# Reordering of head sums, next-tile grids and exponentials around the paired GELUs in the product-key phase

A Trainium2 kernel in raw Bass, reviewed for correctness before it was run.

## The reference

~~~python
import numpy as np
import jax
import jax.numpy as jnp
def _softmax(x, axis=-1):
    return jax.nn.softmax(x, axis=axis)
def _gelu(x):
    return jax.nn.gelu(x, approximate=True)
def _silu(x):
    return jax.nn.silu(x)
def _sigmoid(x):
    return jax.nn.sigmoid(x)
def _layernorm(x, axis=-1, eps=1e-05):
    m = jnp.mean(x, axis=axis, keepdims=True)
    v = jnp.var(x, axis=axis, keepdims=True)
    return (x - m) / jnp.sqrt(v + eps)
def _scatter_add(tgt, idx, src, axis=0):
    return tgt.at[idx].add(src)
def _segment_sum(src, seg, n):
    return jax.ops.segment_sum(src, seg, n)
kernel_name = 'mk_seq_postln_d1_jaxref_r8_00c926'
def setup_inputs(seed: int=0):
    np.random.seed(seed)
    _w = jnp.asarray
    def _L0_attn_setup():
        import jax, jax.numpy as jnp
        import numpy as np
        H = 16
        W = 32
        D_MODEL = 128
        D_FF = 512
        EPS = 1e-05
        def _layernorm(x, g, b):
            mu = jnp.mean(x, axis=-1, keepdims=True)
            var = jnp.mean(jnp.square(x - mu), axis=-1, keepdims=True)
            return (x - mu) * jax.lax.rsqrt(var + EPS) * g + b
        def _sliding_attn(q, k, v, w):
            B, Hh, S, d = q.shape
            nc = S // w
            qc = q.reshape(B, Hh, nc, w, d)
            kp = jnp.pad(k, ((0, 0), (0, 0), (w, w), (0, 0)))
            vp = jnp.pad(v, ((0, 0), (0, 0), (w, w), (0, 0)))
            idx = (jnp.arange(nc) * w)[:, None] + jnp.arange(3 * w)[None, :]
            kc = kp[:, :, idx, :]
            vc = vp[:, :, idx, :]
            scores = jnp.einsum('bhcqd,bhckd->bhcqk', qc, kc)
            q_pos = jnp.arange(nc)[:, None, None] * w + jnp.arange(w)[None, :, None]
            k_pos = jnp.arange(nc)[:, None, None] * w - w + jnp.arange(3 * w)[None, None, :]
            rel = k_pos - q_pos
            valid = (jnp.abs(rel) <= w) & (k_pos >= 0) & (k_pos < S)
            scores = jnp.where(valid[None, None], scores, jnp.float32(-1000000000.0))
            p = jax.nn.softmax(scores, axis=-1)
            out = jnp.einsum('bhcqk,bhckd->bhcqd', p, vc)
            return out.reshape(B, Hh, S, d)
        key = jax.random.key(seed)
        ks = jax.random.split(key, 8)
        B, S = (2, 512)
        src = jax.random.normal(ks[0], (B, S, D_MODEL), dtype=jnp.float32)
        ln1_g = jnp.ones((D_MODEL,), jnp.float32)
        ln1_b = jnp.zeros((D_MODEL,), jnp.float32)
        ln2_g = jnp.ones((D_MODEL,), jnp.float32)
        ln2_b = jnp.zeros((D_MODEL,), jnp.float32)
        W1 = jax.random.normal(ks[1], (D_MODEL, D_FF), jnp.float32) * 0.02
        b1 = jnp.zeros((D_FF,), jnp.float32)
        W2 = jax.random.normal(ks[2], (D_FF, D_MODEL), jnp.float32) * 0.02
        b2 = jnp.zeros((D_MODEL,), jnp.float32)
        return {'src': src, 'ln1_g': ln1_g, 'ln1_b': ln1_b, 'ln2_g': ln2_g, 'ln2_b': ln2_b, 'W1': W1, 'b1': b1, 'W2': W2, 'b2': b2}
    _L0_attn_in = _L0_attn_setup()
    def _L0_ffn_setup():
        import jax, jax.numpy as jnp
        import numpy as np
        H = 8
        KD = 128
        TOPK = 8
        NUM_KEYS = 32
        N_EXPERTS = NUM_KEYS * NUM_KEYS
        N_DIM = 128
        BN_EPS = 1e-05
        def gelu_new(x):
            c = jnp.sqrt(jnp.asarray(2.0 / jnp.pi, x.dtype))
            return 0.5 * x * (1.0 + jnp.tanh(c * (x + 0.044715 * x * x * x)))
        key = jax.random.key(seed)
        ks = jax.random.split(key, 5)
        b, s = (2, 128)
        x = jax.random.normal(ks[0], (b, s, N_DIM), dtype=jnp.float32)
        w_q = jax.random.normal(ks[1], (N_DIM, 2 * H * KD), dtype=jnp.float32) * 0.02
        bn_gamma = jnp.ones((2 * H * KD,), dtype=jnp.float32)
        bn_beta = jnp.zeros((2 * H * KD,), dtype=jnp.float32)
        keys = jax.random.normal(ks[2], (H, NUM_KEYS, 2, KD), dtype=jnp.float32) * 0.02
        down_embed = jax.random.normal(ks[3], (N_EXPERTS, N_DIM), dtype=jnp.float32) * 0.02
        up_embed = jax.random.normal(ks[4], (N_EXPERTS, N_DIM), dtype=jnp.float32) * 0.02
        return {'x': x, 'w_q': w_q, 'bn_gamma': bn_gamma, 'bn_beta': bn_beta, 'keys': keys, 'down_embed': down_embed, 'up_embed': up_embed}
    _L0_ffn_in = _L0_ffn_setup()
    _d = {'L0_attn_src': _L0_attn_in['src'], 'L0_attn_ln1_g': _L0_attn_in['ln1_g'], 'L0_attn_ln1_b': _L0_attn_in['ln1_b'], 'L0_attn_ln2_g': _L0_attn_in['ln2_g'], 'L0_attn_ln2_b': _L0_attn_in['ln2_b'], 'L0_attn_W1': _L0_attn_in['W1'], 'L0_attn_b1': _L0_attn_in['b1'], 'L0_attn_W2': _L0_attn_in['W2'], 'L0_attn_b2': _L0_attn_in['b2'], 'L0_ffn_w_q': _L0_ffn_in['w_q'], 'L0_ffn_bn_gamma': _L0_ffn_in['bn_gamma'], 'L0_ffn_bn_beta': _L0_ffn_in['bn_beta'], 'L0_ffn_keys': _L0_ffn_in['keys'], 'L0_ffn_down_embed': _L0_ffn_in['down_embed'], 'L0_ffn_up_embed': _L0_ffn_in['up_embed']}
    _x0 = _d['L0_attn_src']
    _d['L0_attn_src'] = jax.random.normal(jax.random.fold_in(jax.random.key(seed), 1), (4, 1024, 128), dtype=_x0.dtype)
    del _x0
    return _d
def reference(L0_attn_src, L0_attn_ln1_g, L0_attn_ln1_b, L0_attn_ln2_g, L0_attn_ln2_b, L0_attn_W1, L0_attn_b1, L0_attn_W2, L0_attn_b2, L0_ffn_w_q, L0_ffn_bn_gamma, L0_ffn_bn_beta, L0_ffn_keys, L0_ffn_down_embed, L0_ffn_up_embed):
    def _L0_attn_ref(src, ln1_g, ln1_b, ln2_g, ln2_b, W1, b1, W2, b2):
        import jax, jax.numpy as jnp
        import numpy as np
        H = 16
        W = 32
        D_MODEL = 128
        D_FF = 512
        EPS = 1e-05
        def _layernorm(x, g, b):
            mu = jnp.mean(x, axis=-1, keepdims=True)
            var = jnp.mean(jnp.square(x - mu), axis=-1, keepdims=True)
            return (x - mu) * jax.lax.rsqrt(var + EPS) * g + b
        def _sliding_attn(q, k, v, w):
            B, Hh, S, d = q.shape
            nc = S // w
            qc = q.reshape(B, Hh, nc, w, d)
            kp = jnp.pad(k, ((0, 0), (0, 0), (w, w), (0, 0)))
            vp = jnp.pad(v, ((0, 0), (0, 0), (w, w), (0, 0)))
            idx = (jnp.arange(nc) * w)[:, None] + jnp.arange(3 * w)[None, :]
            kc = kp[:, :, idx, :]
            vc = vp[:, :, idx, :]
            scores = jnp.einsum('bhcqd,bhckd->bhcqk', qc, kc)
            q_pos = jnp.arange(nc)[:, None, None] * w + jnp.arange(w)[None, :, None]
            k_pos = jnp.arange(nc)[:, None, None] * w - w + jnp.arange(3 * w)[None, None, :]
            rel = k_pos - q_pos
            valid = (jnp.abs(rel) <= w) & (k_pos >= 0) & (k_pos < S)
            scores = jnp.where(valid[None, None], scores, jnp.float32(-1000000000.0))
            p = jax.nn.softmax(scores, axis=-1)
            out = jnp.einsum('bhcqk,bhckd->bhcqd', p, vc)
            return out.reshape(B, Hh, S, d)
        B, S, _ = src.shape
        d_head = D_MODEL // H
        qkv = src.reshape(B, S, H, d_head).transpose(0, 2, 1, 3)
        attn = _sliding_attn(qkv, qkv, qkv, W)
        attn = attn.transpose(0, 2, 1, 3).reshape(B, S, D_MODEL)
        x = _layernorm(src + attn, ln1_g, ln1_b)
        ff = jnp.maximum(x @ W1 + b1, 0.0) @ W2 + b2
        return _layernorm(x + ff, ln2_g, ln2_b)
    def _L0_ffn_ref(x, w_q, bn_gamma, bn_beta, keys, down_embed, up_embed):
        import jax, jax.numpy as jnp
        import numpy as np
        H = 8
        KD = 128
        TOPK = 8
        NUM_KEYS = 32
        N_EXPERTS = NUM_KEYS * NUM_KEYS
        N_DIM = 128
        BN_EPS = 1e-05
        def gelu_new(x):
            c = jnp.sqrt(jnp.asarray(2.0 / jnp.pi, x.dtype))
            return 0.5 * x * (1.0 + jnp.tanh(c * (x + 0.044715 * x * x * x)))
        b, n, d = x.shape
        q = jnp.einsum('bnd,de->bne', x, w_q)
        mean = jnp.mean(q, axis=(0, 1))
        var = jnp.var(q, axis=(0, 1))
        q = (q - mean) * jax.lax.rsqrt(var + BN_EPS) * bn_gamma + bn_beta
        q = q.reshape(b, n, 2, H, KD).transpose(2, 0, 1, 3, 4)
        sim = jnp.einsum('pbnhd,hkpd->pbnhk', q, keys)
        sx, ix = jax.lax.top_k(sim[0], TOPK)
        sy, iy = jax.lax.top_k(sim[1], TOPK)
        all_scores = (sx[..., :, None] + sy[..., None, :]).reshape(b, n, H, TOPK * TOPK)
        all_indices = (ix[..., :, None] * NUM_KEYS + iy[..., None, :]).reshape(b, n, H, TOPK * TOPK)
        scores, pk = jax.lax.top_k(all_scores, TOPK)
        indices = jnp.take_along_axis(all_indices, pk, axis=-1)
        wd = down_embed[indices]
        wu = up_embed[indices]
        h = jnp.einsum('bnd,bnhkd->bnhk', x, wd)
        h = gelu_new(h)
        h = jax.nn.softmax(scores, axis=-1) * h
        out = jnp.einsum('bnhk,bnhkd->bnd', h, wu)
        return out
    x = L0_attn_src
    x = _layernorm(x + _L0_attn_ref(x, L0_attn_ln1_g, L0_attn_ln1_b, L0_attn_ln2_g, L0_attn_ln2_b, L0_attn_W1, L0_attn_b1, L0_attn_W2, L0_attn_b2), axis=-1)
    x = _layernorm(x + _L0_ffn_ref(x, L0_ffn_w_q, L0_ffn_bn_gamma, L0_ffn_bn_beta, L0_ffn_keys, L0_ffn_down_embed, L0_ffn_up_embed), axis=-1)
    return x
_drawn_inputs = setup_inputs
def setup_inputs(seed=0):
    import zlib
    import numpy as np
    out = dict(_drawn_inputs(seed))
    spreads = {'L0_attn_ln1_g': (1.0, 0.2),
     'L0_attn_ln1_b': (0.0, 0.1),
     'L0_attn_ln2_g': (1.0, 0.2),
     'L0_attn_ln2_b': (0.0, 0.1),
     'L0_attn_b1': (0.0, 0.475),
     'L0_attn_b2': (0.0, 0.1),
     'L0_ffn_bn_gamma': (1.0, 0.6),
     'L0_ffn_bn_beta': (0.0, 0.8)}
    factors = {'L0_ffn_w_q': 8.0, 'L0_ffn_keys': 8.0, 'L0_ffn_down_embed': 8.0, 'L0_ffn_up_embed': 8.0}
    for name, (base, spread) in spreads.items():
        noise = np.random.default_rng([zlib.crc32(name.encode()), seed]).standard_normal(out[name].shape)
        drawn = base * np.exp(spread * noise) if base else spread * noise
        out[name] = jnp.asarray(drawn.astype(out[name].dtype))
    for name, factor in factors.items():
        out[name] = (out[name] * factor).astype(out[name].dtype)
    return out
~~~

## The kernel before

This version passed the check below.

Parts that the change does not touch are left out, as marked.

~~~python
from contextlib import ExitStack
import concourse.bass as bass
from concourse import mybir
ALU = mybir.AluOpType
ACT = mybir.ActivationFunctionType
AX_X = mybir.AxisListType.X
F32 = mybir.dt.float32
BF16 = mybir.dt.bfloat16
F16 = mybir.dt.float16
P = 128
HEADS = 16
DH = 8
W = 32
WIN = 3 * W
GROUPS = 4
BLOCKS = P // W
VW = 33
FF = 512
FC = FF // P
PK_HEADS = 8
KEYS = 32
TOPK = 8
EXPERTS = KEYS * KEYS
EC = EXPERTS // P
PH = 2 * PK_HEADS
EPS = 1e-5
MASKED = -1e30
FAR = -200.0
SLACK = 2.0 ** -21
TABLES = "natural_log_exp_and_others"
def attention_and_product_keys(nc, x, x_wrapped, ln1_g, ln1_b, ln2_g, ln2_b, w1, b1, w2, b2, w_q, w_qT,
                               gamma, beta, keysT, downT, up, out):
    tokens = x.shape[0]
    NT = tokens // P
    NQ = NT // 4
    TB = 8
    PAIRS = NT // 2
    with ExitStack() as ctx:
        def sb(name, shape, dt=F32):
            return ctx.enter_context(nc.sbuf_tensor(name, shape, dt))
        def sem(name):
            return ctx.enter_context(nc.semaphore(name))
# ... lines 43 to 46 left out
        ps = ctx.enter_context(nc.psum_tensor("ps", [P, 8, 512], F32))
# ... lines 48 to 86 left out
        SCORES = GROUPS * BLOCKS * WIN
# ... lines 88 to 142 left out
        RING = len(weights)
# ... lines 144 to 234 left out
        N_WEIGHTS = 15
# ... lines 236 to 445 left out
        def _(pe):
# ... lines 447 to 477 left out
                            mm.then_inc(scores_done, 1)
            def probs_transpose(t, p, half):
                pe.wait_ge(exp_done, 2 * t + half + 1)
                if half == 0:
                    need(pe, r1_done, t - 1)
                for g in (2 * half, 2 * half + 1):
                    need(pe, pt_copied, GROUPS * t + g - 1)
                    for b in range(BLOCKS):
                        mm = nc.tensor.transpose(ps[0:WIN, 4 + g % 2, b * P:(b + 1) * P],
                                                 probs[p][:, g * BLOCKS + b, :], ident[:])
                    mm.then_inc(pt_done, 1)
            def values(t, p, half):
                if half == 0:
                    pe.wait_ge(v_ready, t + 1)
                need(pe, norm_done, 2 * (t - 1) + half + 1)
                for g in (2 * half, 2 * half + 1):
                    pe.wait_ge(pt_copied, GROUPS * t + g + 1)
                    for b in range(BLOCKS):
                        k = (g % 2) * BLOCKS + b
                        mm = nc.tensor.matmul(ps[:, 6 + half, k * VW:(k + 1) * VW], probsT[g][:, b, :],
                                              v_ones[p][:, b, g, :], start=True, stop=True)
                    mm.then_inc(pv_done, 1)
            def attn_out(t, p, copied):
                pe.wait_ge(norm_done, 2 * t + 2)
                pe.wait_ge(pt_copied, copied)
                view = heads_out[p][:].rearrange("p (g b) c -> p b g c", g=GROUPS)
                for b in range(BLOCKS):
                    mm = nc.tensor.matmul(ps[32 * b:32 * b + 32, 4, 0:P], fold4[:], view[:, b], start=True, stop=True)
                mm.then_inc(attn_done, 1)
            def mask_of(r):
                return bass.ds(r * BLOCKS * WIN, BLOCKS * WIN)
            def b1_tile(t, p, r_next, first, last):
                more = not (last and p == 1)
                probs_transpose(t, p, 0)
                if more:
                    scores(t + 1, 1 - p, 0, mask_of(r_next))
                probs_transpose(t, p, 1)
                values(t, p, 0)
                if not (first and p == 0):
                    attn_out(t - 1, 1 - p, GROUPS * t + 3)
                if more:
                    scores(t + 1, 1 - p, 1, mask_of(r_next))
                values(t, p, 1)
            for half in range(2):
                scores(0, 0, half, mask_of(0))
            BP = TB // 2
            for p in range(2):
                b1_tile(p, p, p + 1, True, False)
            with pe.Fori(1, BP) as j:
                b1_tile(2 * j, 0, 2 * j + 1, False, False)
                b1_tile(2 * j + 1, 1, (2 * j + 2) % TB, False, False)
            with pe.Fori(1, NT // TB - 1) as s:
                with pe.Fori(0, BP) as j:
                    b1_tile(s * TB + 2 * j, 0, 2 * j + 1, False, False)
                    b1_tile(s * TB + 2 * j + 1, 1, (2 * j + 2) % TB, False, False)
            with pe.Fori(0, BP - 1) as j:
                b1_tile(NT - TB + 2 * j, 0, 2 * j + 1, False, False)
                b1_tile(NT - TB + 2 * j + 1, 1, 2 * j + 2, False, False)
            for p in range(2):
                b1_tile(NT - 2 + p, p, TB - 1, False, True)
            attn_out(NT - 1, 1, GROUPS * NT)
            pe.wait_ge(weights_in, 16 * N_WEIGHTS)
            pe.wait_ge(shift_done, 2 * NT)
            pe.wait_ge(r1_done, NT)
            pe.wait_ge(norm_done, 2 * NT)
            nc.tensor.matmul(ps[:, 5, 0:P + 1], ident_bf[:], zeros[:], start=True, stop=False,
                             skip_group_check=True)
            def feed_forward(n, q):
                pe.wait_ge(x1_done, n + 1)
                need(pe, x1T_copied, n)
                for a in range(4):
                    mm = nc.tensor.transpose(ps[:, 0, a * P:(a + 1) * P], x1[q][:, a, :], ident[:])
                mm.then_inc(x1T_done, 1)
                pe.wait_ge(x1T_copied, n + 1)
                for c in range(FC):
                    need(pe, relu_done, FC * n + c - 1)
                    nc.tensor.matmul(ps[:, 1 + c % 2, :], w1_sb[:, c * P:(c + 1) * P], x1T[:], start=True, stop=True
                                     ).then_inc(ff1_done, 1)
                pe.wait_ge(relu_done, FC * (n + 1))
                need(pe, r2_done, n)
                for a in range(4):
                    for c in range(FC):
                        mm = nc.tensor.matmul(ps[:, 3, a * P:(a + 1) * P], hidT[:, c, a * P:(a + 1) * P],
                                              w2_sb[:, c, :], start=(c == 0), stop=(c == FC - 1))
                mm.then_inc(ff2_done, 1)
            def result_products(n, q):
                pe.wait_ge(x3_done, n + 1)
                need(pe, x3T_copied, n)
                for a in range(4):
                    mm = nc.tensor.transpose(ps[:, 4, a * P:(a + 1) * P], x3[q][:, a, 0:P], ident[:])
                mm.then_inc(x3T_done, 1)
                for a in range(4):
                    mm = nc.tensor.matmul(ps[:, 5, 0:P + 1], x3[q][:, a, 0:P], x3[q][:, a, :], start=False, stop=True,
                                          skip_group_check=True)
                mm.then_inc(gram_done, 1)
            feed_forward(0, 0)
            def b2_pe(i, first, last):
                for q in range(2):
                    if not (last and q == 1):
                        feed_forward(2 * i + q + 1, 1 - q)
                    result_products(2 * i + q, q)
            over_pairs(pe, NQ // 2, b2_pe)
            pe.wait_ge(c_dve, 1)
            nc.tensor.matmul(ps[0:1, 6, 0:P], cov[:, P:P + 1], ident[:], start=True, stop=True).then_inc(c_pe, 1)
            pe.wait_ge(c_dve, 2)
            nc.tensor.matmul(ps[:, 7, 0:P], mean_row[:], mean_row[:], start=True, stop=True).then_inc(c_pe, 1)
            pe.wait_ge(c_dve, 3)
            pe.wait_ge(x3T_copied, NQ)
            for k in range(PH):
                mm = nc.tensor.matmul(ps[:, k // 3, (k % 3) * (P + 1):(k % 3 + 1) * (P + 1)],
                                      wq_sb[:, k * P:(k + 1) * P], cov[:], start=True, stop=True)
            mm.then_inc(c_pe, 1)
            pe.wait_ge(c_dve, 8)
            for k in range(PH):
                nc.tensor.matmul(ps[:, 6, k * KEYS:(k + 1) * KEYS], wqT_sb[:, k, :], keys_scaled[:, k, :],
                                 start=True, stop=True)
            nc.tensor.matmul(ps[:, 7, :], ones[:], keys_shifted[:].rearrange("p a k -> p (a k)"), start=True, stop=True
                             ).then_inc(c_pe, 1)
            pe.wait_ge(c_dve, 10)
            def down(t, p, sims=0):
                for half in range(2):
                    if p == 1:
                        pe.wait_ge(gelu_done, 2 * t + half - 1)
                    elif half == 0:
                        need(pe, res_done, t)
                    else:
                        pe.wait_ge(partsT_copied, t + 2)
                        pe.wait_ge(sim_copied, sims)
                    for c in range(4 * half, 4 * half + 4):
                        mm = nc.tensor.matmul(ps[:, 6 + half, (c % 4) * P:(c % 4 + 1) * P],
                                              downT_sb[:, c * P:(c + 1) * P], xT[:, tok(t)], start=True, stop=True)
                    mm.then_inc(down_done, 1)
            def similarities(t, p):
                pe.wait_ge(xT_staged, t + 1)
                need(pe, partsT_copied, t)
                nc.tensor.matmul(ps[:, 7, :], xT_tile[p][:], w_sim[:], start=True, stop=True).then_inc(sim_done, 1)
            def parts_transpose(t, p):
                pe.wait_ge(parts_done, t + 1)
                pe.wait_ge(sim_copied, t + 1)
                if p == 0:
                    need(pe, gelu_done, 2 * t)
                bank = ps[:, 7, :].bitcast(F16)
                for h in range(PK_HEADS):
                    mm = nc.tensor.transpose(bank[:, h * P:(h + 1) * P], parts[:, h].rearrange("p a k -> p (a k)"),
                                             ident_h[:])
                mm.then_inc(partsT_done, 1)
            def grid(t, p, h):
                if h == 0:
                    pe.wait_ge(partsT_copied, t + 1)
                need(pe, gridexp_done, PK_HEADS * t + h - 1)
                for half in range(2):
                    mm = nc.tensor.matmul(ps[:, 2 * (h % 2) + half, :], partsT[p][:, h, :],
                                          spread_keys[:, half * 512:(half + 1) * 512], start=True, stop=True)
                mm.then_inc(grid_done, 1)
            def sum_heads(t, h):
                pe.wait_ge(weighed, PK_HEADS * t + h + 1)
                if h == 0:
                    need(pe, gated_done, t)
                for c in range(EC):
                    mm = nc.tensor.matmul(ps[:, 4 + c // 4, (c % 4) * P:(c % 4 + 1) * P],
                                          weights[h % RING][:, c * P:(c + 1) * P], ident[:], is_transpose=True,
                                          start=(h == 0 and c % 4 == 0), stop=(h == PK_HEADS - 1),
                                          skip_group_check=True)
                mm.then_inc(summed, 1)
            def up_projection(t, gelus):
                pe.wait_ge(gated_done, t + 1)
                pe.wait_ge(gelu_done, gelus)
                for c in range(EC):
                    mm = nc.tensor.matmul(ps[:, 6, 0:P], gated[:, c, :], up_sb[:, c, :], start=(c == 0),
                                          stop=(c == EC - 1))
                mm.then_inc(up_done, 1)
            similarities(0, 0)
            parts_transpose(0, 0)
            similarities(1, 1)
            grid(0, 0, 0)
            grid(0, 0, 1)
            def d_pe(i, first, last):
                for p in range(2):
                    t = 2 * i + p
                    more = not (last and p == 1)
                    grid(t, p, 2)
                    grid(t, p, 3)
                    if more:
                        parts_transpose(t + 1, 1 - p)
                    if not (first and p == 0):
                        up_projection(t - 1, 4 * (i + p))
                    grid(t, p, 4)
                    sum_heads(t, 0)
                    grid(t, p, 5)
                    sum_heads(t, 1)
                    if not last:
                        similarities(t + 2, p)
                    grid(t, p, 6)
                    sum_heads(t, 2)
                    grid(t, p, 7)
                    if p == 0:
                        down(t, 0, NT if last else t + 3)
                    sum_heads(t, 3)
                    if p == 0:
                        down(t + 1, 1)
                    sum_heads(t, 4)
                    sum_heads(t, 5)
                    for h in range(2):
                        if more:
                            grid(t + 1, 1 - p, h)
                        sum_heads(t, 6 + h)
            over_pairs(pe, PAIRS, d_pe)
            up_projection(NT - 1, 2 * NT)
        @block.scalar
        def _(a):
            def copy(out_ap, in_ap):
                return nc.scalar.activation(out_ap, in_ap, ACT.Copy)
            def a_copy(i, first, last):
                for q in range(2):
                    n = 2 * i + q
                    a.wait_ge(a_transposed, n + 1)
                    copy(xT[:, bass.ds(W + n * 512, 512)], ps[:, q, :]).then_inc(a_copied, 1)
            over_pairs(a, NQ // 2, a_copy)
            def exps(t, p):
                for half in range(2):
                    a.wait_ge(shift_done, 2 * t + half + 1)
                    need(a, pt_done, GROUPS * (t - 2) + 2 * half + 2)
                    s = slice(8 * half, 8 * half + 8)
                    nc.scalar.activation(probs[p][:, s, :], shifted[p][:, s, :], ACT.Exp).then_inc(exp_done, 1)
            def probs_copy(t):
                for g in range(GROUPS):
                    a.wait_ge(pt_done, GROUPS * t + g + 1)
                    need(a, pv_done, GROUPS * (t - 1) + g + 1)
                    copy(probsT[g][:].rearrange("p b i -> p (b i)"), ps[0:WIN, 4 + g % 2, :]).then_inc(pt_copied, 1)
            exps(0, 0)
            def b1_act(i, first, last):
                for p in range(2):
                    probs_copy(2 * i + p)
                    if not (last and p == 1):
                        exps(2 * i + p + 1, 1 - p)
            over_pairs(a, PAIRS, b1_act)
            a.wait_ge(weights_in, 16 * N_WEIGHTS)
            def hidden(n):
                a.wait_ge(x1T_done, n + 1)
                need(a, ff1_done, FC * n)
                copy(x1T[:], ps[:, 0, :]).then_inc(x1T_copied, 1)
                need(a, ff2_done, n)
                for c in range(FC):
                    a.wait_ge(ff1_done, FC * n + c + 1)
                    nc.scalar.activation(hidT[:, c, :], ps[:, 1 + c % 2, :], ACT.Relu, bias=b1_col[:, c:c + 1]
                                         ).then_inc(relu_done, 1)
            def result_copy(n):
                a.wait_ge(x3T_done, n + 1)
                copy(xT[:, bass.ds(n * 512, 512)], ps[:, 4, :]).then_inc(x3T_copied, 1)
            hidden(0)
            def b2_act(i, first, last):
                for q in range(2):
                    if not (last and q == 1):
                        hidden(2 * i + q + 1)
                    result_copy(2 * i + q)
            over_pairs(a, NQ // 2, b2_act)
            def gelus(t, p):
                need(a, gated_done, t - 1)
                for half in range(2):
                    a.wait_ge(down_done, 2 * t + half + 1)
                    nc.scalar.activation(act[p][:, half * 512:(half + 1) * 512], ps[:, 6 + half, :],
                                         ACT.Gelu_apprx_tanh).then_inc(gelu_done, 1)
            def best_exps(t, p):
                a.wait_ge(best_done, t + 1)
                nc.scalar.activation(best_exp[p][:], best[p][:], ACT.Exp).then_inc(bestexp_done, 1)
            def log_z(t):
                a.wait_ge(z_done, t + 1)
                nc.scalar.activation(ln_z[:], z[:], ACT.Ln).then_inc(lnz_done, 1)
            def thresholds(t, p):
                a.wait_ge(args_done, t + 1)
                need(a, weighed, PK_HEADS * (t - 1))
                nc.scalar.activation(threshold[p][:], last_arg[:], ACT.Exp).then_inc(threshold_done, 1)
            def parts_copy(t, p):
                a.wait_ge(partsT_done, t + 1)
                copy(partsT[p][:].rearrange("p h i -> p (h i)"), ps[:, 7, :].bitcast(F16)).then_inc(partsT_copied, 1)
            def grid_exp(t, p, h):
                a.wait_ge(grid_done, PK_HEADS * t + h + 1)
                need(a, weighed, PK_HEADS * (t - 1) + h + 1)
                nc.scalar.activation(expgrid[h], ps[:, 2 * (h % 2):2 * (h % 2) + 2, :].rearrange("p a b -> p (a b)"),
                                     ACT.Exp, bias=minus_lnz[p][:, h:h + 1]).then_inc(gridexp_done, 1)
            a.preload_act_table_set(TABLES)
            best_exps(0, 0)
            log_z(0)
            thresholds(0, 0)
            parts_copy(0, 0)
            grid_exp(0, 0, 0)
            grid_exp(0, 0, 1)
            def d_act(i, first, last):
                for p in range(2):
                    t = 2 * i + p
                    more = not (last and p == 1)
                    grid_exp(t, p, 2)
                    grid_exp(t, p, 3)
                    if more:
                        parts_copy(t + 1, 1 - p)
                        best_exps(t + 1, 1 - p)
                    grid_exp(t, p, 4)
                    if more:
                        log_z(t + 1)
                    grid_exp(t, p, 5)
                    if more:
                        thresholds(t + 1, 1 - p)
                    grid_exp(t, p, 6)
                    grid_exp(t, p, 7)
                    if p == 0:
                        gelus(t, 0)
                        gelus(t + 1, 1)
                        a.preload_act_table_set(TABLES)
                    if more:
                        grid_exp(t + 1, 1 - p, 0)
                        grid_exp(t + 1, 1 - p, 1)
            over_pairs(a, PAIRS, d_act)
        @block.vector
        def _(v):
            V = nc.vector
            for p in range(2):
                v.sem_inc(stored[p], 16)
            v.wait_ge(ident_ready, 2)
            V.tensor_reduce(fold4[:], ident[:].rearrange("p (q c) -> p c q", q=4), AX_X, ALU.add).then_inc(consts_ready, 1)
            V.tensor_reduce(quadrant[:], ident[:].rearrange("p (q c) -> p q c", q=4), AX_X, ALU.add
                            ).then_inc(consts_ready, 1)
            V.tensor_reduce(head16[:], ident[:].rearrange("p (h e) -> p h e", e=DH), AX_X, ALU.add
                            ).then_inc(consts_ready, 1)
            V.tensor_copy(spread4[:].rearrange("p (q c) -> p q c", q=4), bcast(ident[0:W, 0:W], 1, 4)
                          ).then_inc(consts_ready, 1)
            V.tensor_copy(ident_bf[:], ident[:]).then_inc(consts_ready, 1)
            v.wait_ge(consts_ready, 5)
            V.tensor_reduce(head_in_group[:], head16[:].rearrange("p (q h) -> p h q", q=4), AX_X, ALU.add
                            ).then_inc(consts_ready, 1)
            V.tensor_copy(ident_h[:], ident[:])
            for q in range(4):
                rows = slice(32 * q, 32 * q + 32)
                one = ident[rows, 32 * q:32 * q + 32]
                V.tensor_copy(spread_keys[rows, :].rearrange("p (i j) -> p i j", i=KEYS),
                              bcast(one, 2, KEYS) if q < 2 else bcast(one, 1, KEYS))
            v.wait_ge(band_spread, 1)
            m = mask[:].rearrange("p (b c) -> p b c", c=WIN)
            V.tensor_copy(m, bcast(ps[:, 2, 0:WIN], 1, TB * BLOCKS)).then_inc(mask_ready, 1)
            v.wait_ge(mask_ready, 1)
            V.memset(m[:, 0, 0:W], MASKED).then_inc(mask_ready, 1)
            V.memset(m[:, TB * BLOCKS - 1, 2 * W:WIN], MASKED).then_inc(mask_ready, 1)
            def shift(t, p, half):
                at = 8 * half
                sc = ps[:, 2 * half:2 * half + 2, 0:BLOCKS * WIN].rearrange("p a (b c) -> p a b c", c=WIN)
                mx = row_max[p][:, at:at + 8]
                v.wait_ge(scores_done, GROUPS * t + 2 * half + 2)
                V.tensor_reduce(mx.rearrange("p (a b) -> p a b", a=2), sc, AX_X, ALU.max).then_inc(max_done, 1)
                v.wait_ge(max_done, 2 * t + half + 1)
                need(v, exp_done, 2 * (t - 2) + half + 1)
                V.tensor_tensor(shifted[p][:, at:at + 8, :].rearrange("p (a b) c -> p a b c", a=2), sc,
                                bcast(mx.rearrange("p (a b) -> p a b", a=2), 3, WIN), ALU.subtract
                                ).then_inc(shift_done, 1)
            def normalise(t, p, half):
                pv = ps[:, 6 + half, 0:8 * VW].rearrange("p (k c) -> p k c", c=VW)
                n = 2 * t + half
                v.wait_ge(pv_done, GROUPS * t + 2 * half + 2)
                V.reciprocal(rdenom[half][:], pv[:, :, 32]).then_inc(norm_step, 1)
                v.wait_ge(norm_step, 2 * n + 1)
                V.tensor_tensor(rdenom_own[half][:], bcast(rdenom[half][:], 2, 4), bcast(quadrant[:], 1, 8), ALU.mult
                                ).then_inc(norm_step, 1)
                v.wait_ge(norm_step, 2 * n + 2)
                if half == 0:
                    need(v, attn_done, t - 1)
                V.tensor_tensor(heads_out[p][:, 8 * half:8 * half + 8, :].rearrange("p k (h d) -> p k h d", h=4),
                                pv[:, :, 0:32].rearrange("p k (h d) -> p k h d", h=4),
                                bcast(rdenom_own[half][:], 3, DH), ALU.mult).then_inc(norm_done, 1)
            def residual(t, i, p):
                v.wait_ge(attn_done, t + 1)
                v.wait_ge(x_in[p], 16 * (i + 1))
                V.tensor_tensor(kept[:, tok(t)], ps[:, 4, 0:P], x_tile[p][:], ALU.add).then_inc(r1_done, 1)
            def group_windows(t, p):
                need(v, scores_done, GROUPS * (t - 1))
                V.tensor_tensor(windows[p][:], bcast(xT[:, tok(t, P + 2 * W)], 1, GROUPS),
                                bcast(quadrant[:], 2, P + 2 * W), ALU.mult).then_inc(windows_ready, 1)
            v.wait_ge(a_copied, NQ)
            group_windows(0, 0)
            group_windows(1, 1)
            shift(0, 0, 0)
            shift(0, 0, 1)
            def b1_dve(i, first, last):
                for p in range(2):
                    t = 2 * i + p
                    if not (last and p == 1):
                        shift(t + 1, 1 - p, 0)
                    if not last:
                        group_windows(t + 2, p)
                    normalise(t, p, 0)
                    if not (first and p == 0):
                        residual(t - 1, i if p == 1 else i - 1, 1 - p)
                    if not (last and p == 1):
                        shift(t + 1, 1 - p, 1)
                    normalise(t, p, 1)
            over_pairs(v, PAIRS, b1_dve)
            residual(NT - 1, PAIRS - 1, 1)
            v.wait_ge(weights_in, 16 * N_WEIGHTS)
            def layernorm(k, src, dst, chain):
                for a in range(4):
                    V.bn_stats(stats[:, a, :], src[:, a, :]).then_inc(stat_step, 1)
                v.wait_ge(stat_step, 8 * k - 4)
                hold(v)
                for a in range(4):
                    V.bn_aggr(moments[:, a, :], stats[:, a, :]).then_inc(stat_step, 1)
                v.wait_ge(stat_step, 8 * k)
                V.tensor_scalar(var_eps[:], moments[:, :, 1], EPS, None, ALU.add).then_inc(var_done, 1)
                v.wait_ge(rstd_done, k)
                for a in range(4):
                    last = V.tensor_scalar(dst[:, a, :], src[:, a, :], moments[:, a, 0:1], rstd[:, a:a + 1],
                                           ALU.subtract, ALU.mult)
                last.then_inc(chain, 1)
            def ln1(n, q, k):
                v.wait_ge(r1_staged, n + 1)
                layernorm(k, r1[q], y2, ln_step)
                v.wait_ge(ln_step, 2 * n + 1)
                V.tensor_tensor(y2[:], y2[:], bcast(ln1_g_all[:], 1, 4), ALU.mult).then_inc(ln_step, 1)
                v.wait_ge(ln_step, 2 * n + 2)
                need(v, x1b2_done, n - 1)
                need(v, x1T_done, n - 1)
                V.tensor_tensor(x1[q], y2[:], bcast(ln1_b_all[:], 1, 4), ALU.add).then_inc(x1_done, 1)
            def ln23(n, q, k):
                v.wait_ge(ff2_done, n + 1)
                v.wait_ge(x1b2_done, n + 1)
                V.tensor_tensor(r2[:], ps[:, 3, :].rearrange("p (a d) -> p a d", a=4), x1_b2[q][:], ALU.add
                                ).then_inc(r2_done, 1)
                v.wait_ge(r2_done, n + 1)
                layernorm(k, r2, r2, r2_normed)
                v.wait_ge(r2_normed, n + 1)
                V.tensor_tensor(r2[:], r2[:], bcast(ln2_g_all[:], 1, 4), ALU.mult).then_inc(r2_scaled, 1)
                v.wait_ge(r2_scaled, n + 1)
                v.wait_ge(xlnb_ready, n + 1)
                V.tensor_tensor(r2[:], r2[:], x_lnb[q][:], ALU.add).then_inc(r2_summed, 1)
                v.wait_ge(r2_summed, n + 1)
                need(v, gram_done, n - 1)
                need(v, x3_kept, n - 1)
                layernorm(k + 1, r2, x3[q][:, :, 0:P], x3_done)
            ln1(0, 0, 1)
            def b2_dve(i, first, last):
                for q in range(2):
                    n = 2 * i + q
                    end = 1 if last and q == 1 else 0
                    if not end:
                        ln1(n + 1, 1 - q, 3 * n + 2)
                    ln23(n, q, 3 * n + 3 - end)
            over_pairs(v, NQ // 2, b2_dve)
            v.wait_ge(gram_done, NQ)
            V.tensor_scalar(cov[:], ps[:, 5, 0:P + 1], 1.0 / tokens, None, ALU.mult).then_inc(c_dve, 1)
            v.wait_ge(c_pe, 1)
            V.tensor_copy(mean_row[:], ps[0:1, 6, 0:P]).then_inc(c_dve, 1)
            v.wait_ge(c_pe, 2)
            V.scalar_tensor_tensor(cov[:, 0:P], ps[:, 7, 0:P], -1.0, cov[:, 0:P], ALU.mult, ALU.add).then_inc(c_dve, 1)
            v.wait_ge(c_pe, 3)
            for b in range(6):
                n = min(3, PH - 3 * b)
                z3 = ps[:, b, 0:n * (P + 1)].rearrange("p (k c) -> p k c", c=P + 1)
                V.tensor_tensor(prod[:, 3 * b:3 * b + n, :], z3[:, :, 0:P], wqT_sb[:, 3 * b:3 * b + n, :], ALU.mult)
                last = V.tensor_copy(q_mean[:, 3 * b:3 * b + n], z3[:, :, P])
            last.then_inc(c_dve, 1)
            v.wait_ge(c_dve, 4)
            V.tensor_reduce(q_var[:], prod[:], AX_X, ALU.add).then_inc(c_var, 1)
            v.wait_ge(c_var, 1)
            V.tensor_scalar(q_var[:], q_var[:], EPS, None, ALU.add).then_inc(c_dve, 1)
            v.wait_ge(c_pool, 1)
            V.tensor_tensor(q_scale[:], q_rstd[:], gamma_sb[:], ALU.mult).then_inc(c_var, 1)
            v.wait_ge(c_var, 2)
            V.tensor_tensor(q_shift[:], q_mean[:], q_scale[:], ALU.mult).then_inc(c_var, 1)
            v.wait_ge(c_var, 3)
            V.tensor_tensor(q_shift[:], beta_sb[:], q_shift[:], ALU.subtract).then_inc(c_dve, 1)
            v.wait_ge(c_dve, 6)
            V.tensor_tensor(keys_scaled[:], keysT_sb[:], bcast(q_scale[:], 2, KEYS), ALU.mult).then_inc(c_dve, 1)
            V.tensor_tensor(keys_shifted[:], keysT_sb[:], bcast(q_shift[:], 2, KEYS), ALU.mult).then_inc(c_dve, 1)
            v.wait_ge(c_pe, 4)
            V.tensor_copy(w_sim[:], ps[:, 6, :]).then_inc(c_dve, 1)
            V.tensor_copy(c_sim[:], ps[:, 7, :]).then_inc(c_dve, 1)
            v.wait_ge(c_dve, 10)
            def top_keys(t, p):
                v.wait_ge(sim_done, t + 1)
                need(v, part_step, 3 * (t - 2) + 1)
                V.tensor_tensor(sim[p][:].rearrange("p a k -> p (a k)"), ps[:, 7, :], c_sim[:], ALU.add
                                ).then_inc(sim_copied, 1)
                v.wait_ge(sim_copied, t + 1)
                hold(v)
                for k in range(PH):
                    last = V.max(top[p][:, k, :], sim[p][:, k, :])
                last.then_inc(top_done, 1)
            def top_pairs(t, p):
                v.wait_ge(top_done, t + 1)
                V.tensor_tensor(top_rel[p][:], top[p][:], stretch(top[p][:, :, 0:1], TOPK), ALU.subtract
                                ).then_inc(top_step, 1)
                v.wait_ge(top_step, 2 * t + 1)
                V.tensor_tensor(cand, bcast(top_rel[p][:, 0:PK_HEADS, :], 3, TOPK),
                                bcast(top_rel[p][:, PK_HEADS:PH, :], 2, TOPK), ALU.add).then_inc(top_step, 1)
                v.wait_ge(top_step, 2 * t + 2)
                hold(v)
                for h in range(PK_HEADS):
                    last = V.max(best[p][:, h, :], cand[:, h].rearrange("p a b -> p (a b)"))
                last.then_inc(best_done, 1)
            def weigh(t, p, h):
                v.wait_ge(gridexp_done, PK_HEADS * t + h + 1)
                need(v, summed, PK_HEADS * t + h + 1 - RING)
                if h == 0:
                    v.wait_ge(threshold_done, t + 1)
                V.scalar_tensor_tensor(weights[h % RING], expgrid[h], threshold[p][:, h:h + 1], expgrid[h],
                                       ALU.is_ge, ALU.mult).then_inc(weighed, 1)
            def gate(t, p):
                v.wait_ge(summed, PK_HEADS * (t + 1))
                v.wait_ge(gelu_done, 2 * t + 2)
                need(v, up_done, t)
                V.tensor_tensor(gated.rearrange("p c i -> p (c i)"), ps[:, 4:6, :].rearrange("p a b -> p (a b)"),
                                act[p], ALU.mult).then_inc(gated_done, 1)
            def last_moments(t):
                v.wait_ge(up_done, t + 1)
# ... lines 988 to 1005 left out
            def d_dve(i, first, last):
                for p in range(2):
                    t = 2 * i + p
                    more = not (last and p == 1)
                    before = not (first and p == 0)
                    weigh(t, p, 1)
                    if more:
                        top_pairs(t + 1, 1 - p)
                    if before:
# ... lines 1015 to 1024 left out
                    weigh(t, p, 7)
                    if more:
                        weigh(t + 1, 1 - p, 0)
                    gate(t, p)
# ... lines 1029 to 1031 left out
_OUT = ((4, 1024, 128), "float32")
def kernel(**inputs):
# ... lines 1034 to 1052 left out
    args = [nc.dram_tensor(k, v.shape, mybir.dt.from_np(v.dtype), kind="ExternalInput").ap() for k, v in arrays.items()]
    out = nc.dram_tensor("out", (4096, 128), F32, kind="ExternalOutput").ap()
# ... lines 1055 to 1058 left out
~~~

## The change

The change starts the next tile's first grid products earlier. On TensorE they are interleaved with the sums of heads 4 and 5 instead of 6 and 7. On ScalarE the exponential of the next tile's head 0 is taken before the pair of GELU calls, while the exp tables are still loaded. This should give VectorE a grid to weigh during the GELUs and the table switch, so the tile boundary has a smaller bubble.

~~~diff
--- before.py
+++ after.py
@@ -674,14 +674,14 @@
                         down(t, 0, NT if last else t + 3)
                     sum_heads(t, 3)
                     if p == 0:
                         down(t + 1, 1)
-                    sum_heads(t, 4)
-                    sum_heads(t, 5)
                     for h in range(2):
+                        sum_heads(t, 4 + h)
                         if more:
                             grid(t + 1, 1 - p, h)
-                        sum_heads(t, 6 + h)
+                    sum_heads(t, 6)
+                    sum_heads(t, 7)
             over_pairs(pe, PAIRS, d_pe)
             up_projection(NT - 1, 2 * NT)
         @block.scalar
         def _(a):
@@ -778,14 +778,15 @@
                     if more:
                         thresholds(t + 1, 1 - p)
                     grid_exp(t, p, 6)
                     grid_exp(t, p, 7)
+                    if more:
+                        grid_exp(t + 1, 1 - p, 0)
                     if p == 0:
                         gelus(t, 0)
                         gelus(t + 1, 1)
                         a.preload_act_table_set(TABLES)
                     if more:
-                        grid_exp(t + 1, 1 - p, 0)
                         grid_exp(t + 1, 1 - p, 1)
             over_pairs(a, PAIRS, d_act)
         @block.vector
         def _(v):
~~~

## The check

The check is the build for the chip, then a run in the instruction-level simulator with its race detector on. The run must end, and the outputs must be finite and agree with the reference within bounds. The ways it can end:

A. it passes
B. a data race: two accesses to the same memory (SBUF, PSUM or DRAM) that nothing orders, a PSUM bank conflict among them
C. a semaphore race: a wait that different increments can meet, or an increment or clear that is not ordered with a wait and can change what the wait sees
D. deadlock or hang: instructions wait on each other for ever, whether the build finds the cycle, the simulator stops, or the run times out
E. NaN or inf turns up in an output or on the way
F. wrong values: finite, but they differ from the reference by more than the check allows
G. a read of memory that was never written or still holds another tile's data, or an access out of bounds
H. the build refuses the kernel: no space, an operand or instruction that the hardware rules do not allow, or a check of the builder such as low-precision accumulation
I. the chip stops the program with an error

## The review, before the run

Only `d_pe` and `d_act` change. Every `then_inc` and `wait_ge` keeps its count, so what is at risk is the order of waits across the in-order engine streams.

**Least trusted place: `grid_exp(t + 1, 1 - p, 0)` ahead of `gelus(t, 0)` when p == 0.** Take the first trip, t = 0, p = 0. There `more` is true even on the last pair, because `last and p == 1` is false.

ScalarE after the change:
- `grid_exp(0, 0, 7)` waits for `grid_done >= 8`.
- `grid_exp(1, 1, 0)` waits for `grid_done >= PK_HEADS * 1 + 0 + 1 = 9`.
- `gelus(0, 0)` follows, and it alone brings `gelu_done` to 1 and 2.

TensorE after the change:
- `grid(0, 0, 7)` brings `grid_done` to 8.
- `down(0, 0, 3)` and `sum_heads(0, 3)` follow.
- `down(1, 1)` takes the p == 1 branch, `pe.wait_ge(gelu_done, 2 * t + half - 1)`. With its t = 1 and half = 0 that is `gelu_done >= 1`.
- `sum_heads(0, 4)` comes next, and only then `grid(1, 1, 0)`, which is the ninth `grid_done` increment.

So TensorE stands at `down(1, 1)` until the first GELU is done. ScalarE stands before that GELU until the ninth grid is done, and that grid lies behind `down(1, 1)` in TensorE's program. Each waits for the other.

Three ways out were examined:
- `gelu_done` is incremented only in `gelus`, and `grid_done` only in `grid`. The heads 0 and 1 issued ahead of the loop belong to tile 0 and are already among the eight.
- The wait in `down` for p == 1 is a plain `wait_ge` with a positive value, so it is not skipped. It is needed as well: `down(t + 1, 1)` overwrites banks 6 and 7, which `gelus(t, 0)` reads.
- VectorE cannot break the cycle. Once it has weighed tile 0's heads, `weigh(1, 1, 0)` needs `gridexp_done >= 9`. `gate(0, 0)` needs `gelu_done >= 2` and comes later.

Before the change ScalarE ran both GELU calls directly after `grid_exp(t, p, 7)`. `down(t + 1, 1)` was therefore released without any grid of tile t+1. The TensorE edit moves `grid(t + 1, 1 - p, 0)` up past one sum, `sum_heads(t, 5)`, but not past `down(t + 1, 1)`. It would have to stand before that call for the new ScalarE order to work.

**Other points checked and found safe**
- Grid banks: `grid(t+1, ., 0)` writes banks 0 and 1 after `gridexp_done >= 8t + 7`, so head 6 has been read. `grid(t+1, ., 1)` writes banks 2 and 3 after 8t + 8, so head 7 has been read.
- `partsT[1 - p]`: the grid waits for `partsT_copied >= t + 2`, and `parts_copy(t + 1)` comes earlier on ScalarE.
- `expgrid[0]` is rewritten only after `weighed >= 8t + 1`. `minus_lnz[1 - p]` should be ready, since `thresholds(t + 1)` waited for `args_done` earlier in the stream.
- Sum order: heads 0 to 7 still accumulate in banks 4 and 5 in order. Only head 0 starts the group, and the grids interleaved between them use other banks.
- p == 1 trips: there are no GELUs or `down` calls, and the new orders agree with each other.
- Activation tables: the moved Exp runs before the GELU switch with the earlier set still loaded, and head 1's Exp follows `preload_act_table_set(TABLES)`.
- Shapes, dtypes, allocation and arithmetic are unchanged, and no new unordered access appears before the stall.

The stall comes in the first product-key trip, before any later value could be wrong.

Chances: A 2%, B 1%, C 1%, D 95%, E 0%, F 1%, G 0%, H 0%, I 0%.

Forecast: D.

## The result

The version deadlocked.

~~~text
DeadlockException: Deadlock detected!
simulate(): machine quiescent with 40 timeline(s) still parked — deadlock:
  core 0 I-235: parked on SemWait { wait: SyncWait { sync_type: semaphore, id: 184, ant_name: Some("out_ready"), wait_mode: sem_ge_imm, wait_value: Some(1), wait_reg: None }, receive_overhead_ns: 0 }
  core 0 I-2395: parked on DeviceAcquire { device: Engine { engine: PE, component: WAIT_STAGE }, role: OTHER, parts: DeviceParts { mask: 65535, mode: 0 } }
  core 0 I-2395: parked on SemWait { wait: SyncWait { sync_type: semaphore, id: 157, ant_name: Some("gelu_done"), wait_mode: sem_ge_imm, wait_value: Some(1), wait_reg: None }, receive_overhead_ns: 29 }
  core 0 I-2396: parked on DeviceAcquire { device: Engine { engine: PE, component: WAIT_STAGE }, role: OTHER, parts: DeviceParts { mask: 65535, mode: 0 } }
  core 0 I-2397: parked on DeviceAcquire { device: Engine { engine: PE, component: WAIT_STAGE }, role: OTHER, parts: DeviceParts { mask: 65535, mode: 0 } }
  core 0 I-2398: parked on DeviceAcquire { device: Engine { engine: PE, component: WAIT_STAGE }, role: OTHER, parts: DeviceParts { mask: 65535, mode: 0 } }
  core 0 I-2400: parked on DeviceAcquire { device: Engine { engine: PE, component: WAIT_STAGE }, role: OTHER, parts: DeviceParts { mask: 65535, mode: 0 } }
  core 0 I-2401: parked on DeviceAcquire { device: Engine { engine: PE, component: WAIT_STAGE }, role: OTHER, parts: DeviceParts { mask: 65535, mode: 0 } }
  core 0 I-2402: parked on DeviceAcquire { device: Engine { engine: PE, component: WAIT_STAGE }, role: OTHER, parts: DeviceParts { mask: 65535, mode: 0 } }
  core 0 I-2403: parked on DeviceAcquire { device: Engine { engine: PE, component: WAIT_STAGE }, role: OTHER, parts: DeviceParts { mask: 65535, mode: 0 } }
  core 0 I-2406: parked on DeviceAcquire { device: Engine { engine: PE, component: ISSUE_QUEUE }, role: OTHER, parts: DeviceParts { mask: 65535, mode: 0 } }
  core 0 I-3530: parked on SemWait { wait: SyncWait { sync_type: semaphore, id: 174, ant_name: Some("grid_done"), wait_mode: sem_ge_imm, wait_value: Some(9), wait_reg: None }, receive_overhead_ns: 4 }
  core 0 I-4728: parked on SemWait { wait: SyncWait { sync_type: semaphore, id: 175, ant_name: Some("gridexp_done"), wait_mode: sem_ge_imm, wait_value: Some(9), wait_reg: None }, receive_overhead_ns: 11 }
  core 0 I-705: parked on SemWait { wait: SyncWait { sync_type: semaphore, id: 182, ant_name: Some("d_var"), wait_mode: sem_ge_imm, wait_value: Some(1), wait_reg: None }, receive_overhead_ns: 8 }
  Core 0: ACT waits for PE, PE waits for ACT.
[cut]
~~~

## The repair

A later version passed the same check. Against the failing version:

~~~diff
--- before.py
+++ after.py
@@ -667,24 +667,26 @@
                     sum_heads(t, 1)
                     if not last:
                         similarities(t + 2, p)
                     grid(t, p, 6)
                     sum_heads(t, 2)
                     grid(t, p, 7)
                     if p == 0:
                         down(t, 0, NT if last else t + 3)
                     sum_heads(t, 3)
+                    if more:
+                        grid(t + 1, 1 - p, 0)
+                    sum_heads(t, 4)
                     if p == 0:
                         down(t + 1, 1)
-                    for h in range(2):
-                        sum_heads(t, 4 + h)
-                        if more:
-                            grid(t + 1, 1 - p, h)
+                    if more:
+                        grid(t + 1, 1 - p, 1)
+                    sum_heads(t, 5)
                     sum_heads(t, 6)
                     sum_heads(t, 7)
             over_pairs(pe, PAIRS, d_pe)
             up_projection(NT - 1, 2 * NT)
         @block.scalar
         def _(a):
             def copy(out_ap, in_ap):
                 return nc.scalar.activation(out_ap, in_ap, ACT.Copy)
             def a_copy(i, first, last):
~~~

## Why

**Fault.** The change reorders two in-order streams so that, for even tiles (p == 0), ScalarE and TensorE each wait for work that stands behind the other's wait. Take the first trip, t = 0, p = 0. There `more` is true.

ScalarE, in code order:
- `grid_exp(t, p, 7)` waits for `grid_done` 8.
- `grid_exp(t + 1, 1 - p, 0)` waits for `PK_HEADS * t + h + 1`, which for tile 1 and head 0 is 9.
- `gelus(t, 0)` follows. In the printed code `gelu_done` is incremented only in `gelus`, and this call is the first.

TensorE, in code order:
- `grid(t, p, 7)` is the eighth grid. Tile 0's heads 0 and 1, issued ahead of the loop, are among the eight.
- `down(t, 0, NT if last else t + 3)` and `sum_heads(t, 3)` follow.
- `down(t + 1, 1)` waits through `pe.wait_ge(gelu_done, 2 * t + half - 1)`. For tile 1, half 0, that is 1.
- In the `for h in range(2)` loop, `sum_heads(t, 4 + h)` and then `grid(t + 1, 1 - p, h)` come next. The latter, at h = 0, is the ninth grid.

The holder of the ninth grid is therefore TensorE, stopped before it at `down(1, 1)`. The holder of the first GELU is ScalarE, stopped before it at `grid_exp(1, 1, 0)`.

**Fit with the message.** Both parked values have one match in the printed code. `gelu_done` at 1 is `down(1, 1)`, half 0. `grid_done` at 9 is `grid_exp(1, 1, 0)`. The closing line agrees: "ACT waits for PE, PE waits for ACT."

The park on `gridexp_done` at 9 fits `weigh(t + 1, 1 - p, 0)` on VectorE. `grid(1, 1, 2)` would wait for the same value, but TensorE stops before reaching it. This park is a consequence. Of the entries on `WAIT_STAGE` and `ISSUE_QUEUE`, one carries I-2395, the id of the `gelu_done` wait itself; the others have higher ids and fit later TensorE work queued behind the wait.

Before the change ScalarE ran both GELU calls directly after `grid_exp(t, p, 7)`, so `down(t + 1, 1)` was released without any grid of the next tile.

**Repair.** The line that matters is `grid(t + 1, 1 - p, 0)`, now placed before `down(t + 1, 1)`. Its own waits are met by earlier ScalarE work: `gridexp_done` 7 from `grid_exp(0, 0, 6)`, and `partsT_copied` 2 from `parts_copy(1, 1)`. `grid_done` reaches 9, the exponential runs, the GELUs run, and `down(1, 1)` gets its 1 and 2.

Leaving `grid(t + 1, 1 - p, 1)` after `down(t + 1, 1)` is consistent, since ScalarE takes `grid_exp(t + 1, 1 - p, 1)` only after the GELUs.

This is a cure. No wait is dropped, and the one in `down` is still needed because `down(t + 1, 1)` overwrites banks 6 and 7, which `gelus(t, 0)` reads. The shown repair leaves ScalarE's new order alone.

By the printed counts, two other moves play no part in breaking the cycle: `sum_heads(t, 4)` placed ahead of `down(t + 1, 1)`, and head 5's sum placed after the second grid. Moving only the first grid was not run.

**Not settled.** The semaphores `out_ready` and `d_var` appear in the list, but their code is left out and the list is cut. That they are only downstream is likely, not shown. Whether the new order gains time is not shown either.

## On a chip

Yes, it would hang on a chip too; this is not run. The code makes the two waits unsatisfiable whatever the timing, and the Trainium skill, "TensorE: Matmul & The Clock Gate", says that only weight loads are pulled ahead while matmuls keep program order and that ScalarE's queue is strict FIFO. The Trainium skill, "Debugging Trainium Hangs", names unsatisfiable semaphore waits as a cause of kernel-level hangs.

## The review in hindsight

The review forecast D, and the result confirmed the mechanism. The deciding step was writing both engines' streams in code order for t = 0, p = 0 and putting numbers on the waits: `grid_done >= 9` on ScalarE against `gelu_done >= 1` on TensorE. Both values appear in the tool's output.

It then looked for a way out by asking who else increments either semaphore, whether the wait is skipped for p == 1, and whether VectorE could help. Its value for `weigh(1, 1, 0)`, `gridexp_done >= 9`, is printed as well.

It also said that `grid(t + 1, 1 - p, 0)` "would have to stand before that call", which is what the repair does.

One safe line was weaker than the rest: `minus_lnz[1 - p]` "should be ready" was inferred, because the code that writes it is left out. It did not bear on the forecast.

## What to carry to other kernels

When work is moved earlier on one engine, write out the new program order of every engine it exchanges semaphores with, and evaluate each wait with numbers for one trip of each parity. For each wait, find the increment that meets it and check that no wait standing before that increment depends on work behind the first wait. Unchanged increment counts do not protect against this: here every count stayed the same and the order alone closed the cycle. A producer moved up past some calls may still stand behind the one call that blocks.
